# A change to a kernel

A Trainium2 kernel in raw Bass. Each change is traced through the code before it is run; then its result is given, and at the end why.

## The inputs

From the reference program:

~~~python
kernel_name = 'mk_xattn_ffn_d4_seqx_r8_a664a6'
~~~

The reference program's inputs, by name, type and shape:

~~~text
x: float32 [8, 128, 128]
ctx_1024: float32 [8, 128, 128]
mask_Bx1xSxS2_bk0: bool [8, 1, 128, 128]
L0_xattn_Wq: float32 [128, 128]
L0_xattn_Wk: float32 [128, 128]
L0_xattn_Wv: float32 [128, 128]
L0_xattn_Wo: float32 [128, 128]
L0_ffn_Ws: float32 [128, 8]
L0_ffn_bs: float32 [8]
L0_ffn_W1: float32 [8, 128, 512]
L0_ffn_b1: float32 [8, 512]
L0_ffn_W2: float32 [8, 512, 128]
L0_ffn_b2: float32 [8, 128]
L1_xattn_W_q: float32 [128, 128]
L1_xattn_W_k: float32 [128, 128]
L1_xattn_W_v: float32 [128, 128]
L1_xattn_W_proj: float32 [128, 128]
L1_xattn_b_proj: float32 [128]
L1_ffn_w_gate: float32 [384, 128]
L1_ffn_w_up: float32 [384, 128]
L1_ffn_w_down: float32 [128, 384]
L2_xattn_Wq: float32 [128, 128]
L2_xattn_bq: float32 [128]
L2_xattn_Wkv: float32 [128, 256]
L2_xattn_bkv: float32 [256]
L2_xattn_Wo: float32 [128, 128]
L2_xattn_bo: float32 [128]
L2_ffn_centroids: float32 [8, 128]
L2_ffn_ln_g: float32 [8, 128]
L2_ffn_ln_b: float32 [8, 128]
L2_ffn_W1: float32 [8, 128, 512]
L2_ffn_b1: float32 [8, 512]
L2_ffn_W2: float32 [8, 512, 128]
L2_ffn_b2: float32 [8, 128]
L3_xattn_Wq: float32 [16, 128, 8]
L3_xattn_bq: float32 [16, 8]
L3_xattn_Wk: float32 [16, 128, 8]
L3_xattn_bk: float32 [16, 8]
L3_xattn_Wv: float32 [16, 128, 8]
L3_xattn_bv: float32 [16, 8]
L3_xattn_Wo: float32 [128, 128]
L3_xattn_bo: float32 [128]
L3_ffn_routers: float32 [4, 128, 16]
L3_ffn_W1: float32 [16, 128, 512]
L3_ffn_W2: float32 [16, 512, 128]
~~~

## The kernel

This version passes the check below. Parts that the changes do not touch are left out, as marked.

~~~python
import concourse.bass as bass
from concourse import mybir
from contextlib import ExitStack
F32 = mybir.dt.float32
BF16 = mybir.dt.bfloat16
I32 = mybir.dt.int32
U32 = mybir.dt.uint32
U8 = mybir.dt.uint8
ALU = mybir.AluOpType
ACT = mybir.ActivationFunctionType
AX = mybir.AxisListType
P = 128
B = 8
D = 128
# ... lines 15 to 18 left out
KB = 4
PHASES = 2 * 8 + 3
F = 512
# ... lines 22 to 27 left out
XG = 8
# ... lines 29 to 41 left out
BITS = [26, 22, 18, 14, 10, 6, 2, 0]
# ... lines 43 to 63 left out
class Mix:
    def __init__(self, layer, kind, E, nb, before, par, xt, logits, exps, route):
        self.layer, self.kind, self.E, self.nb = layer, kind, E, nb
        self.before, self.par = before, par
# ... lines 68 to 70 left out
    def all_stored(self, p):
        return 16 * (self.par[p] + (self.nb + 1 - p) // 2)
# ... lines 73 to 76 left out
def build(nc, a, out):
    ctx = ExitStack()
    with ctx:
# ... lines 80 to 82 left out
        def S(name):
            if name not in sems:
                sems[name] = ctx.enter_context(nc.semaphore(name))
            return sems[name]
# ... lines 87 to 89 left out
        xn = sb("xn", [P, B, D])
# ... lines 91 to 102 left out
        Km = scr[:, 4096:6144].rearrange("p (u c v k) -> p u c v k", u=KB, c=2, v=2)
# ... lines 104 to 149 left out
        b2p = sb("b2p", [E8, D])
# ... lines 151 to 164 left out
        before = sb("before", [P, E16 + 1])
# ... lines 166 to 193 left out
        hs = sb("hs", [P, F])
        hT = sb("hT", [P, F])
        ys = sb("ys", [P, 2, D])
        kv = sb("kv", [P, len(BITS)], I32)
# ... lines 198 to 210 left out
        ohT = scr[0:E8, 1024:1024 + B * P]
        b1z = hT[:, 0:FC * E8 * (2 * E8 - 1)].rearrange("p (c e z) -> p c e z", c=FC, e=E8)
        lnz = hs[:, 0:E8 * (2 * E8 - 1)].rearrange("p (e z) -> p e z", e=E8)
# ... lines 214 to 220 left out
        xsg = scr[:, 0:1024].rearrange("p (a d) -> p a d", a=XG)
# ... lines 222 to 259 left out
        psum = ctx.enter_context(nc.psum_tensor("psum", [P, 8, 512], F32))
        bank = [psum[:, n, :] for n in range(8)]
# ... lines 262 to 280 left out
        def pool_attention(pool, L, tiles):
            n0 = B * L
            for i in tiles:
                if i == KB and L in OB:
                    pool.wait_ge(S("ld_bo"), 16 * 5)
                    pool.tensor_tensor(x[:, :, :], x[:, :, :], bo[:, OB[L], :].unsqueeze(1).to_broadcast([P, B, D]), ALU.add
                                       ).then_inc(S("x_biased"), 1)
                for c in range(2):
                    pool.wait_ge(S("k_copied"), 4 * L + 2 * (i // 4) + c + 1)
                    if i >= KB:
                        pool.wait_ge(S(f"weights_ps{c}"), n0 + i - KB + 1)
                    pool.tensor_tensor(Km[:, i % KB, c, :, :], KT[:, c, i, :].unsqueeze(1).to_broadcast([P, 2, P]),
                                       hmask2[:, :].unsqueeze(2).to_broadcast([P, 2, P]), ALU.mult
                                       ).then_inc(S(f"km_ready{c}"), 1)
# ... lines 295 to 298 left out
        def act_attention(act, L):
            n0 = B * L
            def copies(dst, src_sem, done, row, which):
                for n in which:
                    h, c = n // 2, n % 2
                    act.wait_ge(S(src_sem), 4 * L + n + 1)
                    act.activation(dst[:, c, 4 * h:4 * h + 4, :].rearrange("p b k -> p (b k)"), bank[4 + n],
                                   ACT.Identity, bias=bcol[:, row, c:c + 1]).then_inc(S(done), 1)
# ... lines 307 to 350 left out
        def sum_and_normalise(dve, link, n, add):
            for i, tiles in enumerate(HALVES):
                add(i)
                part_variance(dve, link, n, i, tile_stats(dve, tiles, x))
            for i, tiles in enumerate(HALVES):
                normalise_tiles(dve, n, i, x, xn, tiles)
# ... lines 357 to 370 left out
        def dve_attention(dve, link, L):
# ... lines 372 to 419 left out
            for i in range(B + 2):
# ... lines 421 to 437 left out
                if i == B + 1:
                    normalise_tiles(dve, n, 0, x, xn, range(0, 6))
# ... lines 440 to 460 left out
            normalise_tiles(dve, n, 1, x, xn, PARTS[n][1])
        def unread(pe, b, n):
            for _ in range(n):
                pe.matmul(bank[b], identb[:, :], spareb, start=True, stop=True)
# ... lines 465 to 467 left out
        def pe_xnT(pe, m, ready, n):
            for b in range(B):
                if b == ENDED[0].stop:
                    unread(pe, 5, 5)
                pe.wait_ge(S(ready), n + b + 1)
                ins = pe.transpose(bank[b // 4][:, P * (b % 4):P * (b % 4) + P], xn[:, b, :], ident[:, :])
                if b % 4 == 3:
                    ins.then_inc(S("xnT_ps"), 1)
        def pe_attention(pe, L):
# ... lines 477 to 484 left out
            if L == 3:
                pe.wait_ge(S("y_ready"), M0.nb + M1.nb)
                pe.wait_ge(S("hT_copied"), M0.nb + M1.nb)
# ... lines 488 to 491 left out
            def phase(p, n):
# ... lines 493 to 508 left out
                if scoring:
                    for s in (n, n + 2):
                        rows = slice(32 * s, 32 * s + 32)
                        ins = pe.matmul(bank[2 * c + s // 2][:, 2 * P * n:2 * P * n + 2 * P], QT[rows, c, i, :],
                                        Km[rows, i % KB, c, :, :].rearrange("p v k -> p (v k)"),
# ... lines 514 to 516 left out
                if weighing:
                    for v in range(2):
                        for s in (1 - n, 3 - n):
                            rows = slice(32 * s, 32 * s + 32)
                            k = P * (2 * (1 - n) + v)
                            ins = pe.matmul(bank[WU + s // 2][:, k:k + P], Km[rows, j % KB, d, v, :], Qa[rows, d, :],
# ... lines 523 to 568 left out
            def turn_outputs(i):
                pe.wait_ge(S("oU_copied"), n0 + i + 1)
                if i + 2 < B:
                    pe.wait_ge(S("qa_ready"), n0 + i + 3)
                elif i + 2 == B:
                    pe.wait_ge(S("x_res"), n0 + i)
                for g in range(4):
                    ins = pe.transpose(turned(i)[:, P * g:P * g + P], oU[:, P * g:P * g + P], ident[:, :])
                ins.then_inc(S("avs_ps"), 1)
            def out_transpose(i):
                pe.wait_ge(S("o_ready"), n0 + i + 1)
                pe.transpose(outs(i)[:, 0:P], o_sb[:, :], ident[:, :]).then_inc(S("oT_ps"), 1)
            def out_project(i):
                pe.wait_ge(S("oT_copied"), n0 + i + 1)
                pe.matmul(outs(i)[:, P:2 * P], oT[:, :], wo[:, L, :], start=True, stop=True
                          ).then_inc(S("proj_ps"), 1)
            def turn(n):
                for b in HALVES[n]:
                    pe.wait_ge(S("xn_ready"), XR[L] + b + 1)
                    ins = pe.transpose(bank[6 * n][:, P * (b % 4):P * (b % 4) + P], xn[:, b, :], ident[:, :])
                ins.then_inc(S("xnT_ps"), 1)
            def queries(n):
                pe.wait_ge(S("xnT_copied"), 2 * XT[L] + n // 2 + 1)
                pe.wait_ge(S("k_copied"), 4 * L + n + 1)
                project(wq, xnT, n).then_inc(S("q_ps"), 1)
            for n in range(2):
                project(wk, ctxT, n).then_inc(S("k_ps"), 1)
            for b in range(B):
                ins = pe.matmul(bank[2 + b // 4][:, P * (b % 4):P * (b % 4) + P], ctxT[:, P * b:P * b + P],
                                wv[:, L, :], start=True, stop=True)
                if b % 4 == 3:
                    ins.then_inc(S("v_ps"), 1)
            if L == 1:
# ... lines 602 to 607 stand in the diff
            pe.wait_ge(S("k_copied"), 4 * L + 3)
            turn(1)
            pe.wait_ge(S("q_copied"), 4 * L + 1)
            phase(0, 0)
            queries(2)
            phase(0, 1)
            pe.wait_ge(S("q_copied"), 4 * L + 2)
            pe.wait_ge(S("v_copied"), L + 1)
            phase(1, 0)
            queries(3)
            phase(1, 1)
            pe.wait_ge(S("q_copied"), 4 * L + 4)
            if L == 0:
                pe.wait_ge(S("consts"), 1)
                for c in range(2):
                    mask_zeros(0, c)
            phase(2, 0)
            turn_maxima(0)
            phase(2, 1)
            for i in range(B):
                ahead = i + 1 < B
# ... lines 629 to 634 stand in the diff
                if i > 0:
                    attend(i - 1, 1)
                if i > 1:
                    out_project(i - 2)
                if i == 0 and L > 0:
                    unread(pe, 6, 4)
                if ahead and L == 0:
                    mask_zeros(i + 1, 1)
                phase(2 * i + 4, 0)
                if ahead and L > 0:
                    turn_maxima(i + 1)
                phase(2 * i + 4, 1)
                attend(i, 0)
                if ahead and L == 0:
                    turn_maxima(i + 1)
# ... lines 650 to 655 stand in the diff
            out_transpose(B - 2)
            if L == 0:
                pe.wait_ge(S("fill_ready"), 2)
            unread(pe, 0, 2)
            turn_outputs(B - 1)
            out_project(B - 2)
            unread(pe, 0, 4)
            out_transpose(B - 1)
            unread(pe, 0, 2)
            out_project(B - 1)
            unread(pe, 0, 3)
        def steps(nb, first, last, step):
            for j in range(first, last):
                step(j, j % 2, lambda d, j=j: 0 <= j + d < nb)
        def expert(eng, m, j):
            return j
        def pe_blocks(pe, m, pick):
            n0 = m.before
            w1, w2 = W1[m.layer], W2[m.layer]
            def tokens(j, p):
                pe.wait_ge(S(f"gathered{p}"), m.stored(j, p) + 16)
                if due(n0 + j):
                    pe.wait_ge(S("xsT_copied"), n0 + j)
                pe.transpose(bank[0][:, 0:P], xs[:, p, :], ident[:, :]).then_inc(S("xsT_ps"), 1)
            def hidden(j, p):
                e = expert(pe, m, j)
                pe.wait_ge(S("xsT_copied"), n0 + j + 1)
                pe.matmul(bank[1], xsT[:, p, :], w1[:, bass.ds(e * F, F)], start=True, stop=True
                          ).then_inc(S("h_ps"), 1)
            def transposes(j):
                pe.wait_ge(S("h_ready"), n0 + j + 1)
                if due(n0 + j):
                    pe.wait_ge(S("hT_copied"), n0 + j)
                for c in range(FC):
                    ins = pe.transpose(bank[2][:, P * c:P * c + P], hs[:, P * c:P * c + P], ident[:, :])
# ... lines 691 to 697 left out
            def outputs(j, p):
# ... lines 699 to 702 left out
                for c in range(FC):
                    ins = pe.matmul(bank[3][:, 0:D], hT[:, P * c:P * c + P], w2[:, bass.ds(e * F + P * c, D)],
# ... lines 705 to 719 left out
            steps(m.nb, -1, m.nb + 2, step)
        def act_blocks(act, m):
            n0 = m.before
            def hidden(j, p):
# ... lines 724 to 726 left out
                act.activation(hs[:, :], hb[:, :], ACT.Gelu_apprx_tanh).then_inc(S("h_ready"), 1)
# ... lines 728 to 730 left out
            steps(m.nb, -1, m.nb + 1, step)
        def dve_blocks(dve, link, m, hots, chosen):
            n0 = m.before
            def copy_hT(j):
# ... lines 735 to 737 left out
                dve.tensor_copy(hT[:, :], bank[2]).then_inc(S("hT_copied"), 1)
# ... lines 739 to 743 left out
            def hidden(j):
                e = expert(dve, m, j)
                dve.wait_ge(S("h_ps"), n0 + j + 1)
                bias = b1r[:, bass.ds(e, 1), :].rearrange("p a f -> p (a f)")
                if due(n0 + j):
                    dve.wait_ge(S("h_ready"), n0 + j)
                dve.tensor_tensor(hb[:, :], bank[1], bias, ALU.add).then_inc(S("hb_ready"), 1)
            def outputs(j, p):
                e = expert(dve, m, j)
                bias = b2r[:, e, :]
# ... lines 754 to 759 left out
                dve.tensor_tensor(ys[:, p, :], bank[3][:, 0:D], bias, ALU.add).then_inc(S("y_ready"), 1)
# ... lines 761 to 773 left out
            steps(m.nb, -1, m.nb + 1, step)
# ... lines 775 to 797 left out
        def dve_softmax(dve, link, k, E, bias=None):
            v = lambda t: t[:, 0:B * E].rearrange("p (b e) -> p b e", b=B)
            dve.wait_ge(S("logits"), k.logits + 1)
            if bias is None:
                link(dve, dve.tensor_copy(lg[:, 0:B * E], bank[4][:, 0:B * E]))
            else:
                link(dve, dve.tensor_tensor(v(lg), v(bank[4]), bias.unsqueeze(1).to_broadcast([P, B, E]), ALU.add))
            link(dve, dve.tensor_reduce(r1[:, 0:B].unsqueeze(2), v(lg), AX.X, ALU.max))
            dve.tensor_tensor(v(lg), v(lg), r1[:, 0:B].unsqueeze(2).to_broadcast([P, B, E]), ALU.subtract
                              ).then_inc(S("logits_shifted"), 1)
            dve.wait_ge(S("logits_exp"), k.exps + 1)
            link(dve, dve.tensor_reduce(r1[:, 0:B].unsqueeze(2), v(lt), AX.X, ALU.add))
            link(dve, dve.reciprocal(r1[:, 0:B], r1[:, 0:B]))
            r1w = r1[:, 0:B].unsqueeze(2).to_broadcast([P, B, E]).unsqueeze(3).to_broadcast([P, B, E, ROWS])
            return dve.tensor_tensor(probs, v(lt).unsqueeze(3).to_broadcast([P, B, E, ROWS]), r1w, ALU.mult)
        def act_softmax(act, k, E):
            act.wait_ge(S("logits_shifted"), k.exps + 1)
            act.activation(lt[:, 0:B * E], lg[:, 0:B * E], ACT.Exp).then_inc(S("logits_exp"), 1)
        def pe_choice(pe):
            pe_xnT(pe, 1, "xn_ready", B)
            unread(pe, 5, 3)
            pe_logits(pe, M0, rw[:, 0, :], E8)
            pe_later_weights(pe)
            pe.wait_ge(S("probs"), 1)
            for b in range(B):
                ins = pe.transpose(bank[6 + b // 4][:, P * (b % 4):P * (b % 4) + P],
                                   probs[:, b, :, :].rearrange("p e k -> p (e k)"), ident[:, :])
            ins.then_inc(S("probsT"), 1)
            pe.wait_ge(S("fill_ready"), 2)
            pe.wait_ge(S("late_copied"), 2)
            for b in range(B):
                ins = pe.matmul(bank[2 + b // 4][:, P * (b % 4):P * (b % 4) + P], fill[:, b, :], identb[:, :], start=True, stop=True)
            ins.then_inc(S("late_ps"), 1)
            pe.wait_ge(S("tokens_numbered"), 2)
            pe.wait_ge(S("late_copied"), 5)
            for r in range(len(BITS)):
# ... lines 834 to 839 stand in the diff
            pe.wait_ge(S("late_copied"), 6)
            pe.wait_ge(S("pick_step"), 2)
            pe_prefix(pe, E16).then_inc(S("pick_ps"), 1)
            pe.wait_ge(S("tokens_numbered"), 3)
            def pick(e):
                pe.wait_ge(S("pick_step"), e + 3)
                if e > 1:
                    pe.wait_ge(S("indices"), e - 1)
                for b in range(B):
                    ins = pe.matmul(bank[5 - e % 2][:, 320 + 5 * e:325 + 5 * e], hot[:, e, b, :], tv[:, e, b, :],
                                    start=b == 0, stop=b == B - 1)
                ins.then_inc(S("pick_ps"), 1)
            for e in range(3):
                pick(e)
                if e > 0:
                    unread(pe, 3, 4 * e)
            pe.wait_ge(S("sums_clear"), 1)
            pe_blocks(pe, M0, pick)
        def dve_choice(dve, link):
            dve_softmax(dve, link, M0, E8, bs8[:, :]).then_inc(S("probs"), 1)
            for r, bit in enumerate(BITS):
                dve.tensor_scalar(kv[:, r:r + 1], iotp[:, :], ROWS - 1 if r + 1 < len(BITS) else 3, bit,
                                  ALU.bitwise_and, ALU.logical_shift_left)
            link(dve, dve.memset(lowf[:, 0:1], 0.0))
            for r in range(WHOLE):
                last = dve.tensor_scalar(kvm[:, r:r + 1], kv[:, r + 1:r + 2], -2.0 ** BITS[r], None, ALU.add)
            link(dve, last)
            rows = psum[:, 6:8, :].rearrange("p a n -> p (a n)")
            digit = lambda r: bank[4 + r % 2][:, 400 + r:401 + r]
            dve.wait_ge(S("probsT"), 1)
            def test(r, limit):
                link(dve, dve.tensor_scalar(above, rows, limit.bitcast(F32), None, ALU.is_ge, ALU.add,
                                            accum_out=cnt[:, :]))
                dve.tensor_scalar(enough[:, :], cnt[:, :], CAP - 0.5, 0.25 if r + 1 == len(BITS) else 2.0 ** BITS[r],
                                  ALU.is_ge, ALU.mult).then_inc(S("enough"), 1)
            limit = kv[:, 0:1]
            for r in range(WHOLE):
                test(r, limit)
                if r > 0:
                    link(dve, dve.scalar_tensor_tensor(lowf[:, 0:1], digit(r - 1), -2.0 ** BITS[r - 1], lowf[:, 0:1], ALU.add, ALU.add))
# ... lines 880 to 885 left out
            link(dve, dve.scalar_tensor_tensor(lowf[:, 0:1], digit(r - 1), -2.0 ** BITS[r - 1], lowf[:, 0:1], ALU.add, ALU.add))
            link(dve, dve.tensor_scalar(lowf[:, 1:2], lowf[:, 0:1], -2.0 ** BITS[r], None, ALU.add))
# ... lines 888 to 890 left out
            for r in range(WHOLE + 1, len(BITS)):
                test(r, cand)
                if r + 1 < len(BITS):
                    link(dve, dve.tensor_tensor(base, low, kv[:, r + 1:r + 2], ALU.bitwise_or))
                dve.wait_ge(S("digit_ps"), r + 1)
                link(dve, dve.tensor_scalar(delta, digit(r), -2.0 ** BITS[r], None, ALU.add))
                if r + 1 < len(BITS):
# ... lines 898 to 933 left out
            dve.wait_ge(S("combined"), M0.nb)
            def add(n):
                xv = x[:, 4 * n:4 * n + 4, :].rearrange("p b d -> p (b d)")
                dve.tensor_tensor(xv, xv, bank[6 + n], ALU.add).then_inc(S("x_combined"), 1)
# ... lines 938 to 966 left out
        def dve_quantised_weights(dve, link):
            v = wqr[:, :, :].rearrange("p n (k i) -> p (n k) i", i=32)
            wide = lambda t: t[:, :].unsqueeze(2).to_broadcast([P, 36, 32])
            flat = wqr[:, :, :].rearrange("p n k -> p (n k)")
# ... lines 971 to 975 left out
            link(dve, dve.tensor_scalar(flat, flat, WMAX, -WMAX - 1.0, ALU.min, ALU.max))
            link(dve, dve.tensor_scalar(flat, flat, MAGIC, MAGIC, ALU.add, ALU.subtract))
# ... lines 978 to 993 left out
        def act_later_weights(act):
            act.wait_ge(S("late_ps"), 1)
            for n, dst in enumerate((wq[:, 1, :, 0:DH], wk[:, 1, :, 0:DH])):
# ... lines 997 to 1006 left out
        def act_keep(act):
            act.wait_ge(S("late_ps"), 6)
            act.activation(keepT[:, :, :], psum[:, 2:4, :].rearrange("p a (b q) -> p (a b) q", b=4), ACT.Copy, scale=-1.0 / FILL, bias=1.0).then_inc(S("late_copied"), 1)
# ... lines 1010 to 1030 left out
        def dve_quantised(dve, link):
# ... lines 1032 to 1034 left out
            dve.tensor_reduce(am[:, 6:7], xn[:, :, :].rearrange("p b d -> p (b d)"), AX.X, ALU.max,
# ... lines 1036 to 1084 left out
            def add(n):
                dve.wait_ge(S("down_ps"), n + 1)
                xv = x[:, 4 * n:4 * n + 4, :].rearrange("p b d -> p (b d)")
                dve.scalar_tensor_tensor(xv, bank[n], qw[:, 0:1], xv, ALU.mult, ALU.add).then_inc(S("x_quantised"), 1)
                dve.wait_ge(S("x_quantised"), n + 1)
            sum_and_normalise(dve, link, XL[2], add)
        def act_quantised(act):
# ... lines 1092 to 1094 left out
            act.activation(xnT[:, 512:1024], bank[1], ACT.Identity, scale=scale_of(0)[:, 1:2], bias=magic
# ... lines 1096 to 1099 left out
            for c in range(1, QC):
                act.activation(QG[:, c, :].rearrange("p (h n) -> p h n", h=2), psum[:, PAIRS[c], :], ACT.Identity,
                               scale=qg[:, 1:2], bias=magic).then_inc(S("gate2_taken"), 1)
            for c in range(QC):
# ... lines 1104 to 1109 left out
                act.activation(QV[:, c, :], QV[:, c, :], ACT.Identity, scale=65536.0, bias=magic
                               ).then_inc(S("act_step"), 1)
                act.wait_ge(S("act_step"), 2 * c + 2)
                act.activation(QV[:, c, :], QV[:, c, :], ACT.Relu, bias=unmagic).then_inc(S("gate_scaled"), 1)
            act.wait_ge(S("q_scale"), 3)
            for c in range(QC):
                act.activation(QU[:, c, :].rearrange("p (h n) -> p h n", h=2), psum[:, PAIRS[c], :], ACT.Identity,
                               scale=scale_of(2)[:, 1:2], bias=magic).then_inc(S("up_taken"), 1)
# ... lines 1118 to 1125 left out
            for c in range(1, QC):
                act.activation(QV[:, c, :], QV[:, c, :], ACT.Identity, scale=scale_of(3)[:, 1:2], bias=magic
                               ).then_inc(S("act_scaled"), 1)
            act.wait_ge(S("q_scale"), 5)
            act.activation(QV[:, 2, :], QV[:, 2, :], ACT.Identity, scale=scale_of(4)[:, 1:2], bias=magic
                           ).then_inc(S("act_step"), 1)
            act.wait_ge(S("act_step"), 2 * QC + 1)
            act.activation(QV[:, 2, :], QV[:, 2, :], ACT.Identity, bias=unmagic).then_inc(S("act_scaled"), 1)
            act.wait_ge(S("b2_folded_ps"), 1)
            act.activation(b2p[:, :], bank[6][0:E8, P:P + D], ACT.Copy).then_inc(S("b2_folded"), 1)
        def pool_quantised(pool):
            pool.memset(hT[:, :], 0.0).then_inc(S("b1z_clear"), 1)
            pool.memset(hs[:, :], 0.0).then_inc(S("b1z_clear"), 1)
# ... lines 1139 to 1147 left out
        def pe_quantised(pe):
# ... lines 1149 to 1201 left out
            unread(pe, 5, 4)
            turn_b1()
            unread(pe, 5, 4)
            fold_b2(range(E8 - 2))
            unread(pe, 5, 3)
            pe_scale(pe, 4)
            fold_b2(range(E8 - 2, E8))
            for c, n in ((0, 0), (0, 1), (1, 0), (2, 0), (1, 1), (2, 1)):
                if c == 0:
                    pe.wait_ge(S("o_whole"), n + 1)
                elif c == 1:
# ... lines 1213 to 1215 left out
                for b in HALVES[n]:
# ... lines 1217 to 1221 left out
        LAY = [M1] + MC
# ... lines 1223 to 1233 left out
        def rows_in(li, g):
            n = g // XG + 1
            if li >= 0:
                n += (NG - g % XG + XG - 1) // XG * li + (NG8 - g % XG + XG - 1) // XG
# ... lines 1238 to 1263 left out
        def act_stage(act, li, d):
# ... lines 1265 to 1269 left out
            for u, e in enumerate(staged_experts(mybir.EngineType.Activation, li, d)):
                ins = act.activation(W2d[d % len(W2d)][:, F * u:F * u + F], W2[k.layer][:, bass.ds(e * F, F)], ACT.Copy)
            ins.then_inc(S("w2_staged"), 1)
        def act_steps(act, li, hidden, outputs):
            nb = LAY[li + 1].nb
# ... lines 1275 to 1277 left out
            for t in range(nb + 2):
                if t < nb:
# ... lines 1280 to 1285 left out
        def act_routed(act):
            act_xnT(act, M1.xt)
            for n in range(2):
                act.wait_ge(S("ohT_ps"), n + 1)
                act.activation(ohT[:, 512 * n:512 * n + 512], bank[6 + n][0:E8, :], ACT.Copy).then_inc(S("ohT_copied"), 1)
            for n, dst in enumerate((hs, hT)):
                act.wait_ge(S("bias_ps"), n + 1)
                act.activation(dst[:, :], bank[6 + n], ACT.Copy).then_inc(S("bias_copied"), 1)
# ... lines 1294 to 1315 left out
                n = chain_group(li, g)
                act.wait_ge(S("h_ps"), n + 1)
                if g > 1:
                    act.wait_ge(S("hT_ps"), n - 1)
                act.activation(hsg[:, g % 2, :], bank[1 + g % 2], ACT.Silu).then_inc(S("h_ready"), 1)
            def outputs(g):
                act.wait_ge(S("y_ps"), chain_group(li, g) + 1)
                if g == 0:
                    act.wait_ge(S("wslot_ready"), li + 1)
                act.activation(rows[:, g, 0:D], bank[[5, 7][g % 2]][:, 0:D], ACT.Copy,
                               scale=wslot[:, ORDER[g]:ORDER[g] + 1]).then_inc(S("y_ready"), 1)
            act_steps(act, li, hidden, outputs if li < NT - 1 else None)
        def pool_routed(pool):
            k = M1
            pool.wait_ge(S("group1_ready"), k.route + 1)
            pool.tensor_tensor(tokg[:, :, :, :], group1[:, :, :].unsqueeze(2).to_broadcast([P, B, 2, NG]),
                               tok2[:, :, :].unsqueeze(3).to_broadcast([P, B, 2, NG]), ALU.mult
                               ).then_inc(S("tokg_ready"), 1)
            pool.wait_ge(S("rowi_ready"), k.route + 1)
            pool.wait_ge(S("xn_stored"), 32)
            def gather(g):
                q = ORDER8[g]
                if g >= XG:
                    pool.wait_ge(S("xsT_ps"), chain_group(-1, g - XG) + 1)
                pool.indirect_dma_start(xsg[:, g % XG, :], None, xn_d[0:B * P + P, :],
                                        bass.IndirectOffsetOnAxis(rowi[:, q:q + 1], 0)
                                        ).then_inc(S(f"rows_in{g % XG}"), 16)
            def scatter(g):
                q = ORDER8[g]
                pool.wait_ge(S("y_ready"), chain_group(-1, g) + 1)
                pool.indirect_dma_start(yb_d[:, :], bass.IndirectOffsetOnAxis(tok[:, q:q + 1], 0),
# ... lines 1347 to 1364 stand in the diff
            pool.wait_ge(S("group1_ready"), k.route + 1)
            pool.tensor_tensor(fromg[:, 0:nt, 0, :], groupn[:, 0:nt, :],
                               offs[:, min(li, 1), 0:nt].unsqueeze(2).to_broadcast([P, nt, NG]), ALU.mult
                               ).then_inc(S("tokg_ready"), 1)
            pool.wait_ge(S("rowi_ready"), k.route + 1)
            if li == 0:
                pool.wait_ge(S("xn_stored"), 64)
            else:
                pool.wait_ge(S("rows_stored"), 16 * NG * li)
            def gather(g):
                q = ORDER[g]
                if g >= XG:
                    pool.wait_ge(S("xsT_ps"), chain_group(li, g - XG) + 1)
                pool.indirect_dma_start(rows[:, g, :], None, rows_from[li][:, :],
                                        bass.IndirectOffsetOnAxis(rowi[:, q:q + 1], 0)
                                        ).then_inc(S(f"rows_in{g % XG}"), 16)
            for g in range(NG):
                if g == 2:
                    pool.wait_ge(S("w3_ready"), li + 1)
                    pool.tensor_tensor(wg[:, 0:nt, :, :], groupn[:, 0:nt, :].unsqueeze(3).to_broadcast([P, nt, NG, 3]),
                                       w3[:, 0:nt, :].unsqueeze(2).to_broadcast([P, nt, NG, 3]), ALU.mult
                                       ).then_inc(S("wg_ready"), 1)
                gather(g)
            for g in range(NG - XG, NG):
                pool.wait_ge(S(f"rows_in{g % XG}"), rows_in(li, g))
            if li < NT - 1:
                link(pool, pool.tensor_scalar(padded[:, :], rows[:, :, 2 * D], PAD_ID - 0.5, 100.0, ALU.is_ge, ALU.mult))
                pool.tensor_tensor(erevn, erev[:, :].unsqueeze(1).to_broadcast([P, NG, E16]),
                                   padded[:, :].unsqueeze(2).to_broadcast([P, NG, E16]), ALU.add
                                   ).then_inc(S("pads_marked"), 1)
                return
# ... lines 1396 to 1425 left out
        def dve_stage(dve, li, d):
# ... lines 1427 to 1433 left out
            for u, e in enumerate(staged_experts(mybir.EngineType.DVE, li, d)):
# ... lines 1435 to 1440 left out
        def dve_routed(dve, link):
# ... lines 1442 to 1445 left out
            normalise_tiles(dve, 6, 0, xn, xn2, range(B))
# ... lines 1447 to 1468 left out
                q = ORDER8[g]
                return nb1[:, :, NS * q:NS * q + NS] if q < GS else nbd[:, q - GS, :, :]
            def copy_xsT(g):
                n = chain_group(-1, g)
                dve.wait_ge(S("xsT_ps"), n + 1)
                if g > 1:
                    dve.wait_ge(S("h_ps"), n - 1)
                if not static(-1, g):
                    dve.wait_ge(S("w1_staged"), staged(-1, 2 * (ORDER8[g] - GS) + 1))
                blocks = lambda t: t.rearrange("p (u s) -> p u s", u=NS)
                dve.tensor_tensor(blocks(xsT[:, g % 2, :]), blocks(bank[0][:, 0:P]),
                                  lane_columns(g)[:, FC, :].unsqueeze(2).to_broadcast([P, NS, SB]), ALU.mult
                                  ).then_inc(S("xsT_copied"), 1)
            def copy_hT(g):
                n = chain_group(-1, g)
                dve.wait_ge(S("hT_ps"), n + 1)
                if g > 1:
                    dve.wait_ge(S("y_ps"), n - 1)
                b = lane_columns(g)[:, 0:FC, :]
                four = lambda t: t.rearrange("p (c u s) -> p c u s", c=FC, u=NS)
                dve.tensor_tensor(four(hTg[:, g % 2, :]), four(bank[[3, 6][g % 2]]),
                                  b.unsqueeze(3).to_broadcast([P, FC, NS, SB]), ALU.max).then_inc(S("hT_copied"), 1)
            ready = w1_ready_at(-1)
            dve_stage(dve, -1, 0)
            copy_xsT(0)
            dve_stage(dve, -1, 1)
            for t in range(k.nb + 1):
                if t > 0:
                    copy_hT(t - 1)
                if t + 1 < k.nb:
                    copy_xsT(t + 1)
# ... lines 1500 to 1506 stand in the diff
                h = slice(4 * n, 4 * n + 4)
                link(dve, dve.tensor_tensor(x[:, h, :], x[:, h, :], yt[:, h, :], ALU.add))
            sum_and_normalise(dve, link, XL[3], add)
        def dve_choose(dve, link, li, part, tiles):
            E, n, b0 = E16, len(tiles), tiles[0]
            cut = lambda t: t[:, E * b0:E * (b0 + n)].rearrange("p (b e) -> p b e", b=n)
            best = r1[:, b0:b0 + n]
            wide = best.unsqueeze(2).to_broadcast([P, n, E])
            dve.wait_ge(S("logits"), logits_due(li, part))
            logits = bank[4 if part == 0 else 0]
            link(dve, dve.tensor_reduce(best.unsqueeze(2), cut(logits), AX.X, ALU.max))
            link(dve, dve.tensor_tensor(cut(lg), cut(logits), wide, ALU.subtract))
            if li == 0:
                reversed_ids = erev[:, :].unsqueeze(1).to_broadcast([P, n, E])
            else:
                dve.wait_ge(S("pads_marked"), li)
                reversed_ids = erevn[:, b0:b0 + n, :]
            link(dve, dve.scalar_tensor_tensor(cut(ranked), cut(lg), TIE, reversed_ids, ALU.is_ge, ALU.mult))
            link(dve, dve.tensor_reduce(best.unsqueeze(2), cut(ranked), AX.X, ALU.max))
            return dve.scalar_tensor_tensor(cut(ohb), wide, E16 + 0.5, cut(ranked), ALU.min, ALU.is_equal)
        def dve_layer(dve, link, li):
            k = LAY[li + 1]
            nt = OLD[li]
            E = E16
            v = lambda t: t[:, 0:nt * E].rearrange("p (b e) -> p b e", b=nt)
            def copy_yT(l, g):
                dve.wait_ge(S("yT_ps"), NG * l + g + 1)
                dve.tensor_copy(xnT[:, P * (g % 8):P * (g % 8) + P], bank[[5, 7][g % 2]][:, P:2 * P]
                                ).then_inc(S("yT_copied"), 1)
            def copy_xsT(g):
                n = chain_group(li, g)
# ... lines 1538 to 1589 left out
            for t in range(k.nb + 1):
                if t > 0:
                    copy_hT(t - 1)
                if t + 1 < k.nb:
# ... lines 1594 to 1627 left out
            for c in range(FC):
                ins = pe.transpose(bank[[3, 6][g % 2]][:, P * c:P * c + P], hsg[:, g % 2, P * c:P * c + P], ident[:, :])
            ins.then_inc(S("hT_ps"), 1)
        def pe_outputs(pe, li, g):
            n = chain_group(li, g)
            pe.wait_ge(S("hT_copied"), n + 1)
            if not static(li, g):
                pe.wait_ge(S("w2_staged"), staged(li, 2 * (order(li)[g] - GS) + 1))
            if g > 1:
                pe.wait_ge(S("y_ready"), n - 1)
                if 0 <= li < NT - 1:
                    pe.wait_ge(S("yT_copied"), NG * li + g - 1)
            for c in range(FC):
                for u in range(NS):
                    ins = pe.matmul(bank[[5, 7][g % 2]][SB * u:SB * u + SB, 0:D],
                                    hTg[:, g % 2, P * c + SB * u:P * c + SB * u + SB],
                                    weights(W2, W2d, li, g, u)[:, P * c:P * c + D],
                                    start=c == 0, stop=c == FC - 1, skip_group_check=True)
            ins.then_inc(S("y_ps"), 1)
        def pe_tokens(pe, li, g, buffer):
            pe.wait_ge(S(f"rows_in{g % XG}"), rows_in(li, g))
            pe.wait_ge(S("xsT_copied"), chain_group(li, g))
            pe.transpose(bank[0][:, 0:P], buffer, ident[:, :]).then_inc(S("xsT_ps"), 1)
        def pe_routed(pe):
            k = M1
            for n in range(2):
                for b in range(4 * n, 4 * n + 4):
                    if b == ENDED[0].stop:
                        unread(pe, 5, 9)
                    pe.wait_ge(S("xn_ready"), 5 * B + b + 1)
                    ins = pe.transpose(bank[n][:, P * (b % 4):P * (b % 4) + P], xn[:, b, :], ident[:, :])
# ... lines 1659 to 1665 stand in the diff
                                identb[:, :], start=True, stop=True)
# ... lines 1667 to 1678 stand in the diff
                pe.matmul(bank[4][:, 256:256 + NG], identb[:, :], blank[:, n, :], start=n == 0, stop=False)
            for b in range(B):
                for n in range(2):
# ... lines 1682 to 1688 stand in the diff
                if t < k.nb:
                    pe_hidden(pe, -1, t)
                if 0 < t <= k.nb:
                    pe_turn_hidden(pe, -1, t - 1)
                if t + 1 < k.nb:
                    pe_tokens(pe, -1, t + 1, xsg[:, (t + 1) % XG, :])
                if t > 1:
                    pe_outputs(pe, -1, t - 2)
        def pe_layer(pe, li):
            k = LAY[li + 1]
            nt = OLD[li]
            E = E16
            def turn_rows(g):
                n = chain_group(li, g)
                pe.wait_ge(S("y_ready"), n + 1)
                pe.transpose(bank[[5, 7][g % 2]][:, P:2 * P], rows[:, g, 0:D], ident[:, :]).then_inc(S("yT_ps"), 1)
            def next_logits(g):
                pe.wait_ge(S("yT_copied"), NG * li + g + 1)
                if g == 0:
                    pe.wait_ge(S("wslot_ready"), li + 1)
                ins = pe.matmul(bank[4 if g < FIRST else 0][:, E * g:E * g + E], xnT[:, P * (g % 8):P * (g % 8) + P], rw16[:, li + 1, :],
                                start=True, stop=True)
                if g in (FIRST - 1, NG - 1):
                    ins.then_inc(S("logits"), 1)
            if li == 0:
                for n in range(2):
                    for b in range(4 * n, 4 * n + 4):
                        pe.wait_ge(S("xn_ready"), 8 * B + b + 1)
                        ins = pe.transpose(bank[n][:, P * (b % 4):P * (b % 4) + P], xn[:, b, :], ident[:, :])
                    ins.then_inc(S("xnT_ps"), 1)
                pe.wait_ge(S("ld_rw16"), 16)
                unread(pe, 5, 3)
                pe_logits(pe, k, rw16[:, 0, :], E)
                unread(pe, 6, 10)
            else:
                unread(pe, 6, 6)
# ... lines 1725 to 1733 left out
            unread(pe, 6, 18)
# ... lines 1735 to 1743 left out
            unread(pe, 6, 14)
# ... lines 1745 to 1787 left out
        def _(sp):
# ... lines 1789 to 1799 left out
            for n, k in enumerate(["w_gate", "w_up"]):
# ... lines 1801 to 1808 left out
            for n, k in enumerate(["W_q", "W_k", "W_v", "W_proj"]):
                sp.dma_start(wraw[:, 6 + n, :], a["L1_xattn_" + k]).then_inc(S("ld_wt"), 16)
            for n, k in enumerate(["ln_g", "ln_b", "centroids"]):
# ... lines 1812 to 1823 left out
            for n, k in enumerate(["L1_xattn_b_proj", "L2_xattn_bo", "L3_xattn_bo"]):
# ... lines 1825 to 1837 left out
            sp.dma_start(xn_d[B * P:B * P + P, :], hT[:, 0:D]).then_inc(S("spare_cleared"), 16)
# ... lines 1839 to 1844 left out
            sp.dma_start(xn_d[0:B * P, :].rearrange("(b p) d -> p b d", p=P), xn[:, :, :]).then_inc(S("xn_stored"), 16)
# ... lines 1846 to 1848 left out
            sp.wait_ge(S("y_ready"), M0.nb)
# ... lines 1850 to 1858 left out
            for n, t in enumerate((xn, x)):
# ... lines 1860 to 1865 left out
        def _(pool):
# ... lines 1867 to 1874 left out
                               base=0, pattern=[[-1, P]], channel_multiplier=1).then_inc(S("ident_ready"), 1)
            pool.wait_ge(S("brow_clear"), 1)
            link(pool, pool.memset(brow[:, :, DH:DH + 1], 1.0))
            pool.memset(brow[0:8, :, DH:DH + 1], 0.0).then_inc(S("brow_clear"), 1)
            pool.memset(wq[:, :, :, :], 0.0)
            pool.memset(half[:, :], -0.5)
            link(pool, pool.memset(wk[:, :, :, :], 0.0))
            pool.wait_ge(S("ld_w0"), 32)
            pad(PAD[0:2])
            pool.memset(tri[:, :], 1.0)
            pool.memset(hmask[:, :], 1.0)
            pool.memset(Va[:, :, :, DH:DH + 1], 1.0)
            link(pool, pool.memset(Mp[:, :, :], 0.0))
            pool_rstd(pool, link, XL[0], 0)
            link(pool, pool.affine_select(out=hmask[:, :], in_=hmask[:, :], compare_op=ALU.is_ge, fill=0.0, base=0,
                                          pattern=[[-ROWS, HC]], channel_multiplier=1))
            link(pool, pool.affine_select(out=hmask[:, :], in_=hmask[:, :], compare_op=ALU.is_ge, fill=0.0,
                                          base=ROWS - 1, pattern=[[ROWS, HC]], channel_multiplier=-1))
            link(pool, pool.tensor_tensor(hmask4[:, :], hmask[:, 0:HV], hmask[:, HV:HC], ALU.add))
            pool.tensor_tensor(hmask2[:, :], hmask4[:, 0:2], hmask4[:, 2:4], ALU.add)
            pool.wait_ge(S("ident_ready"), 1)
            pool.tensor_copy(identb[:, :], ident[:, :]).then_inc(S("consts"), 1)
            pool.memset(ones[:, :], 1.0)
            pool.memset(onesb[:, :], 1.0)
            pool.memset(hT[:, :], 0.0).then_inc(S("zero"), 1)
            pool.iota(iot[:, :], [[1, P]], 0, 0)
            pool.iota(iotp[:, :], [[0, 1]], 0, 1)
            link(pool, pool.affine_select(out=tri[:, :], in_=tri[:, :], compare_op=ALU.is_gt, fill=0.0, base=0,
                                          pattern=[[1, P]], channel_multiplier=-1))
            pool.tensor_scalar(erev[:, :], iot[:, 0:E16], -1.0, float(E16), ALU.mult, ALU.add)
            pool.tensor_copy(lanes[:, :], iot[:, :])
# ... lines 1906 to 1911 stand in the diff
            pool.memset(blocks[:, 0:1], 0.0)
            pool.tensor_scalar(own[:, :], identb[:, :], OWN, None, ALU.mult)
            pool.memset(ohb[:, :], 0.0)
            pool.memset(padrow[:, 0:2 * D], 0.0)
            pool.memset(padrow[:, 2 * D:RW], float(PAD_ID))
            for n, spare_rows in enumerate((B * P, NG * P)):
                pool.tensor_scalar(offs[:, n, :], iot[:, 0:NG], float(P), -float(spare_rows), ALU.mult, ALU.add)
                pool.memset(zrow[:, n, 0:NG], float(spare_rows))
                pool.memset(zrow[:, n, NG:2 * NG], 0.0)
            link(pool, pool.tensor_scalar(tiles[:, :], iot[:, 0:B], float(P), None, ALU.mult))
            link(pool, pool.tensor_scalar(ids[:, :, :], tiles[:, :].unsqueeze(2).to_broadcast([P, B, RW - 2 * D]), row[:, 0:1], None,
                                          ALU.add))
# ... lines 1924 to 1931 stand in the diff
                    pool.wait_ge(S("xn_ready"), XR[L] + B)
                pool_attention(pool, L, range(first, B))
                if L == 0:
                    pool.wait_ge(S("ld_mask"), 16)
                    pool.tensor_scalar(fill[:, :, :], mask8[:, :, :], 1.0, -FILL, ALU.subtract, ALU.mult
                                       ).then_inc(S("fill_ready"), 1)
                for i in range(2):
                    pool_rstd(pool, link, XL[L] + 1, i)
                if L == 0:
                    pool.wait_ge(S("ld_w"), 16 * (len(PAD) - 2))
                    pad(PAD[2:])
                    pool_choice(pool, link)
                if L == 1:
                    pool_quantised(pool)
                if L == 2:
                    pool_rstd(pool, link, 6, 0)
                    pool.wait_ge(S("spare_cleared"), 16 * 5)
                    pool_routed(pool)
                if L == 3:
                    for li in range(NT):
                        pool_layer(pool, link, li)
        @block.scalar
        def _(act):
            act.dma_start(x[:, :, :], a["x"].rearrange("b p d -> p b d")).then_inc(S("ld_x"), 16)
            for n, k in enumerate(["L0_xattn_Wq", "L0_xattn_Wk"]):
                act.dma_start(wraw[:, n, :], a[k]).then_inc(S("ld_w0"), 16)
            for n in range(2):
                act.wait_ge(S("ctx_ps"), n + 1)
                act.activation(ctxT[:, 512 * n:512 * n + 512], bank[n], ACT.Copy).then_inc(S("ctx_copied"), 1)
            act.wait_ge(S("bcol_ps"), 1)
            act.activation(bcol[:, :, :].rearrange("p n c -> p (n c)"), bank[2][:, 0:16], ACT.Copy
# ... lines 1963 to 1979 left out
        def _(dve):
            link = Link(S("dve_step"))
            dve.wait_ge(S("ld_x"), 16)
            for L in range(4):
                if L == 0:
                    part_variance(dve, link, 0, 0, tile_stats(dve, range(B), x))
                    normalise_tiles(dve, 0, 0, x, xn, range(B))
# ... lines 1987 to 1993 left out
                if L == 2:
                    dve.wait_ge(S("xn_ready"), 6 * B)
                    part_variance(dve, link, 6, 0, tile_stats(dve, range(B), xn))
# ... lines 1997 to 2030 left out
HALVES = [range(0, 4), range(4, 8)]
ENDED = [range(0, 6), range(6, 8)]
PARTS = [[range(B)], ENDED, HALVES, ENDED, HALVES, ENDED, [range(B)], HALVES, ENDED]
# ... lines 2034 to 2052 left out
~~~

## The check

Each version is built for the chip and then run in the instruction-level simulator with its race detector on. The run must end, and the outputs must be finite and agree with the reference within bounds. A version can fail by a data race, a semaphore race, a deadlock, NaN or inf, wrong values, a read of memory that it has not written, or a refusal by the build. The simulator fills memory that was never written with NaN and refuses most reads of bytes that still belong to an earlier tile.

## Change 1, to the kernel above

~~~diff
--- before.py
+++ after.py
@@ -602,6 +602,8 @@
                 pe.wait_ge(S("x_combined"), 2)
             for n in range(2, 4):
                 project(wk, ctxT, n).then_inc(S("k_ps"), 1)
+            if L == 3:
+                unread(pe, 0, 16)
             turn(0)
             queries(0)
             queries(1)
@@ -629,6 +631,8 @@
                 phase(2 * i + 3, 0)
                 if ahead and L == 0:
                     mask_zeros(i + 1, 0)
+                if i == B - 1 and L == 1:
+                    unread(pe, 0, 4)
                 if i > 1:
                     out_transpose(i - 2)
                 phase(2 * i + 3, 1)
@@ -650,6 +654,8 @@
                 if i == 0 and L > 0:
                     pe.wait_ge(S("qa_ready"), n0 + 2)
                     unread(pe, 7, 2)
+                if i == B - 1 and L == 1:
+                    unread(pe, 0, 2)
                 if i > 0:
                     turn_outputs(i - 1)
             attend(B - 1, 1)
@@ -834,6 +840,8 @@
                 pe.wait_ge(S("enough"), r + 1)
                 pe.matmul(bank[4 + r % 2][:, 400 + r:401 + r], same[:, :], enough[:, :], start=True, stop=True
                           ).then_inc(S("digit_ps"), 1)
+                if r + 1 < len(BITS):
+                    unread(pe, 3, 4)
             pe.wait_ge(S("pick_step"), 1)
             pe.transpose(bank[4][:, P:2 * P], low.bitcast(F32).to_broadcast([P, P]), ident[:, :]
                          ).then_inc(S("pick_ps"), 1)
@@ -1347,18 +1355,19 @@
                                         ysg[:, g, :], None).then_inc(S("rows_out"), 16)
             for g in range(XG):
                 gather(g)
-            flat = lambda t: t.rearrange("p b d -> p (b d)")
-            pool.tensor_tensor(flat(x[:, :, :]), flat(x[:, :, :]), flat(xn[:, :, :]), ALU.add).then_inc(S("x_plus"), 1)
-            pool.wait_ge(S("x_plus"), 1)
-            for n, bias in enumerate((hs, hT)):
-                pool.wait_ge(S("bias_copied"), n + 1)
-                xv = flat(x[:, 4 * n:4 * n + 4, :])
-                pool.tensor_tensor(xv, xv, bias[:, :], ALU.add).then_inc(S("x_plus"), 1)
+            def plus(n):
+                xv, xnv = (t[:, 4 * (n % 2):4 * (n % 2) + 4, :].rearrange("p b d -> p (b d)") for t in (x, xn))
+                if n > 1:
+                    pool.wait_ge(S("x_plus"), n - 1)
+                    pool.wait_ge(S("bias_copied"), n - 1)
+                pool.tensor_tensor(xv, xv, (xnv, xnv, hs[:, :], hT[:, :])[n], ALU.add).then_inc(S("x_plus"), 1)
             pool.wait_ge(S("tok_ready"), k.route + 1)
             for g in range(k.nb):
                 scatter(g)
                 if g + XG < k.nb:
                     gather(g + XG)
+                elif g < k.nb - XG + 4:
+                    plus(g - (k.nb - XG))
         def pool_layer(pool, link, li):
             k = LAY[li + 1]
             nt = OLD[li]
@@ -1500,7 +1509,7 @@
                 for d in range(2, 2 * GD):
                     if ready[d] == t:
                         dve_stage(dve, -1, d)
-            dve.wait_ge(S("x_plus"), 3)
+            dve.wait_ge(S("x_plus"), 4)
             dve_values(dve, 3)
             def add(n):
                 dve.wait_ge(S(f"yt_ld{n}"), 16)
@@ -1659,7 +1668,7 @@
                 ins.then_inc(S("xnT_ps"), 1)
             unread(pe, 5, 3)
             pe_logits(pe, k, rw[:, 1, :], E8)
-            unread(pe, 2, 4)
+            unread(pe, 2, 20)
             pe_counts(pe, k, E8)
             for b in range(B):
                 ins = pe.matmul(bank[6 + b // 4][0:E8, P * (b % 4):P * (b % 4) + P], ohb[:, E8 * b:E8 * b + E8],
@@ -1667,12 +1676,13 @@
                 if b % 4 == 3:
                     ins.then_inc(S("ohT_ps"), 1)
             pe.wait_ge(S("b2_folded"), 1)
-            for b in range(B):
-                pe.wait_ge(S("ohT_copied"), b // 4 + 1)
-                ins = pe.matmul(bank[6 + b // 4][:, P * (b % 4):P * (b % 4) + P], ohT[:, P * b:P * b + P], b2p[:, :],
-                                start=True, stop=True)
-                if b % 4 == 3:
-                    ins.then_inc(S("bias_ps"), 1)
+            def biases(n):
+                pe.wait_ge(S("ohT_copied"), n + 1)
+                for b in HALVES[n]:
+                    ins = pe.matmul(bank[6 + n][:, P * (b % 4):P * (b % 4) + P], ohT[:, P * b:P * b + P], b2p[:, :],
+                                    start=True, stop=True)
+                ins.then_inc(S("bias_ps"), 1)
+            biases(0)
             pe.wait_ge(S("lane1_ready"), 1)
             pe.wait_ge(S("tokg_ready"), k.route + 1)
             for n in range(2):
@@ -1682,7 +1692,8 @@
                     ins = pe.matmul(bank[4][:, 256:256 + NG], lane1[:, :, b], tokg[:, b, n, :],
                                     start=False, stop=b == B - 1 and n == 1)
             ins.then_inc(S("tok_ps"), 1)
-            unread(pe, 2, 8)
+            biases(1)
+            unread(pe, 2, 6)
             pe.wait_ge(S("bias_copied"), 2)
             pe_tokens(pe, -1, 0, xsg[:, 0, :])
             for t in range(k.nb + 2):
@@ -1906,6 +1917,7 @@
             pool.tensor_scalar(groups[:, :], iot[:, 0:NG], OWN / P - GS, None, ALU.add)
             pool.tensor_scalar(far[:, :], iot[:, 0:E16], -float(SB), float(SB * (E16 - 1)), ALU.mult, ALU.add)
             pool.tensor_copy(row[:, :], iotp[:, :])
+            pool_attention(pool, 0, range(KB))
             pool.tensor_scalar(blank[:, 0, :], iot[:, 0:NG], float(P), float(B * P), ALU.mult, ALU.add)
             pool.tensor_copy(blank[:, 1, :], iotp[:, 0:1].to_broadcast([P, NG]))
             pool.tensor_scalar(jrow[:, :], iot[0:1, 0:NB], float(SB), None, ALU.mult)
@@ -1924,8 +1936,9 @@
             pool.tensor_scalar(tiles[:, :], iot[:, 0:B], float(P), OWN - P * (B + GS), ALU.mult, ALU.add
                                ).then_inc(S("consts"), 1)
             for L in range(4):
-                first = 1 if L == 3 else 0
-                pool_attention(pool, L, range(first))
+                first = [KB, 0, 0, 1][L]
+                if L > 0:
+                    pool_attention(pool, L, range(first))
                 if L > 0:
                     for i in range(2):
                         pool_rstd(pool, link, XL[L], i)
~~~

### Trace

1. Hunks in order.
 - `pe_attention`: for L == 3, 16 unread matmuls into bank 0 before `turn(0)`.
 - L == 1, i == 7: 4 unread matmuls into bank 0 after `phase(17, 0)`, and 2 more before `turn_outputs(6)`.
 - `pe_choice`: 4 unread matmuls into bank 3 after each of digit rounds 0 to 6.
 - `pool_routed`: three x additions become four `plus(n)` calls inside the scatter loop; touches x, xn, hs, hT, `x_plus`, `bias_copied`.
 - `dve_routed`: `x_plus` wait goes from 3 to 4.
 - `pe_routed`: unread in bank 2 goes from 4 to 20; bias matmuls split into `biases(0)` and `biases(1)`, with the `tok_ps` group between them; a later unread goes from 8 to 6.
 - Pool setup: tiles 0..3 of attention 0 run before `blank`, `jrow`, `own` and others; the L loop then starts at KB for L = 0.

2. L == 3, bank 0. `unread` issues `pe.matmul(bank[b], identb[:, :], spareb, start=True, stop=True)`, so it overwrites the bank. `turn(0)` used to be its first writer, behind `xn_ready`; the new matmuls come before that wait. Can DVE still be reading bank 0 in `copy_xsT` of M1? PE has waited for `hT_copied` at M0.nb + M1.nb. DVE issues `copy_xsT(nb-1)` at t = nb-2 and `copy_hT(nb-1)` at t = nb, on a strict FIFO engine. The full `hT_copied` count therefore covers the last bank 0 read. The L == 3 K projections are read from banks 4 to 7 and V is in banks 2 and 3, so nothing live is lost.

3. L == 1, i == 7, bank 0. Scores go to `bank[2 * c + s // 2]`, so c = 0 uses banks 0 and 1. The last c = 0 scoring phase is 14, issued at i = 5 as `phase(2 * i + 4)`. Its readers should feed `turn_maxima(7)`, which is issued at i = 6 before these matmuls; the body of that function is left out. The tail already runs `unread(pe, 0, 2)` between `out_transpose` and `out_project` for tiles 6 and 7, so `outs` of those tiles is not in bank 0. No conflict appears in the printed lines.

4. Digit loop, bank 3. Who last wrote bank 3, and has it been read? Before the loop:
 `ins = pe.matmul(bank[2 + b // 4][:, ...], fill[:, b, :], identb[:, :], ...)`, then `ins.then_inc(S("late_ps"), 1)`.
 For b = 4..7 this fills all four 128-column parts of bank 3 with the turned mask.
 The reader is `act_keep`: `act.wait_ge(S("late_ps"), 6)`, then `act.activation(keepT, psum[:, 2:4, :], ...)` with `late_copied` incremented by 1. It reads all of banks 2 and 3.

5. Which wait orders PE after that read? Before the loop PE waits for `late_copied` 5. After the loop, just before `pe_prefix`, it waits for `late_copied` 6. `act_keep` needs `late_ps` 6, which the fill matmuls finish, while the weight copies begin at `late_ps` 1. In that numbering the weight copies account for counts 1 to 5 (the fill matmuls themselves wait for only 2) and the mask copy is count 6. Lines 997 to 1006, which hold the later weight copies, are left out, but the separate wait for 6 is consistent only with one more copy outstanding through the loop.

6. Run by hand.
 - r = 0: PE waits for `enough` 1, writes bank 4 column 400, then 4 matmuls overwrite bank 3.
 - r = 3: `enough` 4, bank 5 column 403, bank 3 again.
 - r = 6: bank 4 column 406, bank 3 again.
 - r = 7: no unread.
 The passing loop touched only banks 4 and 5, so waiting for 5 was enough. The existing `unread(pe, 3, 4 * e)` after `pick(e)` comes after the wait for 6.

7. Can `enough` order it indirectly? DVE increments `enough` after `probsT` and its count over banks 6 and 7. The printed DVE lines contain no wait on `late_copied` or keepT. `tokens_numbered` 2 is also awaited, and its producer is not shown, though its name ties it to numbering rather than to the mask. PE and ScalarE have separate streams, so nothing printed orders the ScalarE read of bank 3 before PE's write. The Trainium skill's PSUM page says a TensorE write and a ScalarE read on one bank and quadrant collide, and the hardware does not arbitrate. An early overwrite would also corrupt keepT, but the missing order is met first.

8. `plus`. M1.nb is at least 8, since the passing code gathers XG = 8 groups. Gathers cover g + 8 < nb, and the `elif` covers g = nb-8..nb-5, giving n = 0, 1, 2, 3 once each. `plus(0)` and `plus(1)` add xn to halves 0 and 1. `plus(2)` waits for `x_plus` 1 and `bias_copied` 1 and adds hs to half 0. `plus(3)` waits for 2 and 2 and adds hT to half 1. DVE waits for 4, which matches the total. The other operands are SBUF and legal on Pool. hs and hT are now read later; the printed M1 code uses hsg and hTg, whose placement is left out. No printed line overwrites them in that window.

9. `biases`. `biases(0)` waits for `ohT_copied` 1 and writes bank 6; ScalarE's one-hot copy of bank 6 is over by then. `biases(1)` waits for 2 and writes bank 7. ScalarE copies both one-hot halves before waiting on `bias_ps`, so there is no cycle there. Between the two, PE waits for `lane1_ready` and `tokg_ready`. Pool makes tokg after `group1_ready`, before anything that needs biases. The producers of `lane1_ready` and `group1_ready` are not printed. `bias_copied` 2 still precedes the token loop. The longer bank 2 unread extends one that already stood at that point, adding no new kind of access.

10. Early Pool attention. hmask2 is produced before the linked `affine_select` on tri, and that link stands between it and the first use. Tiles 0..3 wait for `k_copied` 1 or 2 and need no `weights_ps`. wk, ones, brow and ident were issued earlier, and `consts` 1 was issued before the move, so the K projection seems not to need the later setup. The L = 0 remainder is range(4, 8), so each `km_ready` count still arrives once and in tile order. No cycle appears.

11. Weighing. The only access without a closing line is bank 3 in the digit loop: PE may overwrite it after `late_copied` 5 while ScalarE's mask copy, count 6, is still to come or in progress. A race detector should report it on an early round. The remaining doubt is the unprinted numbering of the late copies. The forecast is a data race on PSUM bank 3.

Verdict before the run: it fails with a data race (chance of passing: 24 in 100).

### Result

The version failed with a data race.

~~~text
PsumBankConflict: PSUM bank conflict (core 0): PE WRITE(psum) and the earlier Activation READ(psum) both use PSUM bank 3, partitions 0-31, and nothing orders them: the earlier instruction is Activation instruction #62 and engine PE is only synchronized with Activation instructions through #61.
Prior Instruction I-1073 : ACT Activation wait:S[late_ps]>=6 out=[dt.bfloat16@lanesx_set:[[1536, 128], [1, 1024]]] in=[dt.float32@psum_set+1024:[[4096, 128], [1, 1024]], 1, 0.0000000000000000000000000000007888609052210118, 0] func=ActivationFunctionType.Copy  update:S[late_copied]++1
Current Instruction I-8298 :  PE Matmult out=[dt.float32@psum_set+1536:[[4096, 128], [1, 512]]] in=[dt.bfloat16@fill_set:[[1024, 128], [1, 512]], dt.bfloat16@identb_set:[[128, 128], [1, 128]]] start_tensor_calc=True stop_tensor_calc=True tile_size=(128, 128) tile_position=(0, 0) 
~~~

## Trying a fix

Steps 4 to 7 found this fault. I-1073, Activation #62, is the mask copy behind `late_ps` 6; I-8298 is a new `unread` matmul into bank 3. PE is synchronized only through #61, matching its `late_copied` wait of 5; the sixth increment must precede the first `unread` into bank 3, and a wait for it before the loop gives that.

~~~diff
--- before.py
+++ after.py
@@ -836,5 +836,5 @@
             ins.then_inc(S("late_ps"), 1)
             pe.wait_ge(S("tokens_numbered"), 2)
-            pe.wait_ge(S("late_copied"), 5)
+            pe.wait_ge(S("late_copied"), 6)
             for r in range(len(BITS)):
                 pe.wait_ge(S("enough"), r + 1)
~~~

Waiting for `late_copied` 6 orders every digit-loop write to bank 3 after the mask copy. Activation #62 immediately follows #61 and waits only for `late_ps` 6, whose matmuls PE has already issued, so a cycle is unlikely. No count changes. The larger risk is a second fault in code reached later, such as the bank 0 matmuls of layer 1 or the later `plus` and `biases` calls, whose surrounding lines are partly left out. Chance of passing: 80 in 100.

The patched version passed the check.

The pass confirms that ordering the mask copy before the loop closes the race, and that no cycle arises; the patched version was not run on a chip. It cures the fault and keeps every added matmul. It gives up the overlap of the mask copy with round 0's digit matmul, which a wait just before the first `unread` would keep. "No count changes" holds for increments only: the awaited count rises from 5 to 6. That `late_ps` 6 is already issued rests partly on left-out lines.

## Why change 1 failed

Two engines on one PSUM bank and quadrant need an order, even when one or both only read; the rule is on the Trainium skill's PSUM page. Before the change the loop wrote only banks 4 and 5, and `unread(pe, 3, 4 * e)` stood behind the wait for 6. On a chip `keepT` could come out wrong if the write overlaps the read or comes before it; this was not run there.

The trace in hindsight. Steps 4 to 7 decided it, and they hold. The message settles the doubt of steps 5 and 11 about the numbering of the late copies: the mask copy was still unordered behind the wait for 5. Steps 2, 3, 8, 9 and 10 rested partly on left-out lines; the patched version passed with those hunks unchanged, which closes them together, in the simulator only.

To carry over. When filler matmuls are added to a stretch of PE code, find the accesses of the chosen PSUM bank by other engines, reads and writes alike, and check that each is ordered against the filler. For an earlier access, a wait that puts PE behind it, directly or through another engine, must stand before the filler, not after it.
